# A change to a kernel

A Trainium2 kernel in raw Bass. Each change is traced through the code before it is run; then its result is given, and at the end why.

## The inputs

From the reference program:

~~~python
kernel_name = 'mk_recurrent_d1_jaxref_r8_7c90e2'
_drawn_inputs = setup_inputs
def setup_inputs(seed: int=0):
    np.random.seed(seed)
    _w = jnp.asarray
    def _L0_attn_setup():
        import jax, jax.numpy as jnp
        import numpy as np
        D_MODEL = 256
        NUM_HEADS = 16
        HEAD_DIM = D_MODEL // NUM_HEADS
        SCALE = HEAD_DIM ** (-0.5)
        ALPHA = 1.0
        key = jax.random.key(seed)
        ks = jax.random.split(key, 9)
        B, T = (2, 256)
        s = 0.02
        w = lambda k: jax.random.normal(k, (D_MODEL, D_MODEL), jnp.float32) * s
        b = lambda k: jax.random.normal(k, (D_MODEL,), jnp.float32) * s
        return {'x': jax.random.normal(ks[0], (B, T, D_MODEL), jnp.float32), 'q_w': w(ks[1]), 'q_b': b(ks[2]), 'k_w': w(ks[3]), 'k_b': b(ks[4]), 'v_w': w(ks[5]), 'v_b': b(ks[6]), 'o_w': w(ks[7]), 'o_b': b(ks[8])}
    _L0_attn_in = _L0_attn_setup()
    def _L0_ffn_setup():
        import jax, jax.numpy as jnp
        import numpy as np
        NUM_EXPERTS = 8
        HIDDEN = 256
        INTER = 256
        TOP_K = 2
        key = jax.random.key(seed)
        ks = jax.random.split(key, 7)
        hidden_states = jax.random.normal(ks[0], (4, 256, HIDDEN), dtype=jnp.float32)
        gate_w = jax.random.normal(ks[1], (HIDDEN, NUM_EXPERTS), dtype=jnp.float32) * 0.02
        fc1_w = jax.random.normal(ks[2], (NUM_EXPERTS, HIDDEN, INTER), dtype=jnp.float32) * 0.02
        fc1_b = jnp.zeros((NUM_EXPERTS, INTER), dtype=jnp.float32)
        fc2_w = jax.random.normal(ks[3], (NUM_EXPERTS, INTER, HIDDEN), dtype=jnp.float32) * 0.02
        fc2_b = jnp.zeros((NUM_EXPERTS, HIDDEN), dtype=jnp.float32)
        alpha = jax.random.normal(ks[4], (NUM_EXPERTS,), dtype=jnp.float32)
        return {'hidden_states': hidden_states, 'gate_w': gate_w, 'fc1_w': fc1_w, 'fc1_b': fc1_b, 'fc2_w': fc2_w, 'fc2_b': fc2_b, 'alpha': alpha}
    _L0_ffn_in = _L0_ffn_setup()
    _d = {'L0_attn_x': _L0_attn_in['x'], 'L0_attn_q_w': _L0_attn_in['q_w'], 'L0_attn_q_b': _L0_attn_in['q_b'], 'L0_attn_k_w': _L0_attn_in['k_w'], 'L0_attn_k_b': _L0_attn_in['k_b'], 'L0_attn_v_w': _L0_attn_in['v_w'], 'L0_attn_v_b': _L0_attn_in['v_b'], 'L0_attn_o_w': _L0_attn_in['o_w'], 'L0_attn_o_b': _L0_attn_in['o_b'], 'L0_ffn_gate_w': _L0_ffn_in['gate_w'], 'L0_ffn_fc1_w': _L0_ffn_in['fc1_w'], 'L0_ffn_fc1_b': _L0_ffn_in['fc1_b'], 'L0_ffn_fc2_w': _L0_ffn_in['fc2_w'], 'L0_ffn_fc2_b': _L0_ffn_in['fc2_b'], 'L0_ffn_alpha': _L0_ffn_in['alpha']}
    _x0 = _d['L0_attn_x']
    _d['L0_attn_x'] = jax.random.normal(jax.random.fold_in(jax.random.key(seed), 1), (4, 1024, 256), dtype=_x0.dtype)
    del _x0
    return _d
def setup_inputs(seed=0):
    import zlib
    import numpy as np
    out = dict(_drawn_inputs(seed))
    spreads = {'L0_ffn_fc1_b': (0.0, 0.8), 'L0_ffn_fc2_b': (0.0, 0.8)}
    factors = {'L0_attn_q_w': 8.0,
     'L0_attn_q_b': 8.0,
     'L0_attn_k_w': 8.0,
     'L0_attn_k_b': 8.0,
     'L0_attn_v_w': 8.0,
     'L0_attn_v_b': 8.0,
     'L0_attn_o_w': 8.0,
     'L0_attn_o_b': 8.0,
     'L0_ffn_gate_w': 8.0,
     'L0_ffn_fc1_w': 8.0,
     'L0_ffn_fc2_w': 8.0,
     'L0_ffn_alpha': 8.0}
    for name, (base, spread) in spreads.items():
        noise = np.random.default_rng([zlib.crc32(name.encode()), seed]).standard_normal(out[name].shape)
        drawn = base * np.exp(spread * noise) if base else spread * noise
        out[name] = jnp.asarray(drawn.astype(out[name].dtype))
    for name, factor in factors.items():
        out[name] = (out[name] * factor).astype(out[name].dtype)
    return out
~~~

## The kernel

This version passes the check below. Parts that the changes do not touch are left out, as marked.

~~~python
import concourse.bass as bass
from concourse import mybir
from contextlib import ExitStack
fp32 = mybir.dt.float32
bf16 = mybir.dt.bfloat16
i32 = mybir.dt.int32
ALU = mybir.AluOpType
ACT = mybir.ActivationFunctionType
AX = mybir.AxisListType
P = 128
B, T, D = 4, 1024, 256
H, HD = 16, 16
E = 8
KT = D // P
TB = T // P
NT = B * TB
HQ = 4
NQ = B * H // HQ
QF = HQ * HD
# ... lines 20 to 22 left out
BANK = 512
# ... lines 24 to 27 left out
DECAY_ROWS = (TB - 1) + 2
# ... lines 29 to 31 left out
for ib in range(TB):
    width = P * (ib + 1)
    if width > BANK:
        PIECES += [(ib, 0, h, 1, BANK) for h in range(HQ)]
        width -= BANK
    PIECES += [(ib, P * (ib + 1) - width, h, BANK // width, width) for h in range(0, HQ, BANK // width)]
NP = len(PIECES)
TYPES = [[[(0, h, 0)] for h in range(HQ)]]
for jb in range(1, TB // 2):
    TYPES.append([[(jb, h, 0), (TB - jb, h, T - P * jb)] for h in range(HQ)])
TYPES.append([[(TB // 2, h, 0), (TB // 2, h + 1, T // 2)] for h in range(0, HQ, 2)])
# ... lines 43 to 46 left out
SLOT = {(k, u): HQ * (k % 2) + ((u + 2) % HQ if k == 0 else u) for k, u, _ in UNITS}
NSLOT = 2 * HQ
# ... lines 49 to 60 left out
PADS_ITEM = 24
INVERT_ITEM = 4
def stream(ahead, more=2):
    items = [("piece", ahead, i) for i in range(AHEAD if ahead else 0, NP)]
    items += [("piece", ahead + 1, i) for i in range(AHEAD_OF_MAXIMA)] + [("maxima", ahead, 0)]
# ... lines 66 to 72 stand in the diff
ROUNDS = 4
FIRST_TAIL = 1 + AUG * ROUNDS
LAST_ITEM = PRO + WIN * (NQ - 2) + len(stream(1, more=1))
# ... lines 76 to 81 stand in the diff
assert max(b - a for a, b in zip(MOVES, MOVES[1:])) <= CH
PIECE = 2 * P
A_PIECES = KT * T // PIECE
CT = BANK // P
CHUNKS = 2
assert CHUNKS * CT == TB
PLAIN = 1
# ... lines 89 to 93 left out
PAIRS = TB // 2
assert DEEP == PAIRS
AHEAD_OF_PRODUCT = 2
def rnd_of(n, j):
    return n // CH if isinstance(n, int) else LOOP_ROUND[0] * (STEP // CH) + j // CH
# ... lines 99 to 112 left out
def items_at(i, n):
    steps = 8 * CHUNKS * (B - PLAIN)
    at = 8 * i + n
    count = lambda k: max(0, -(-(k - SKIP) * PRO // (steps - SKIP)))
    return count(at + 1) - count(at)
def is_last(q):
    return isinstance(q, int) and q == NQ - 1
# ... lines 120 to 126 left out
def attention_moe_kernel(nc, x, wqT, wkT, wvT, woT, qb, kb, vb, ob, gate, w1, b1, w2, b2, alpha,
# ... lines 128 to 131 left out
    with ctx:
        def sb(name, shape, dt=fp32):
            return ctx.enter_context(nc.sbuf_tensor(name, shape, dt))
        def sem(name):
            return ctx.enter_context(nc.semaphore(name))
        k_parts = nc.dram_tensor("k_parts", [NSPLIT, NQ * QF, T], bf16).ap()
        q_parts = nc.dram_tensor("q_parts", [NSPLIT, NQ * QF, T], bf16).ap()
        xn_dram = nc.dram_tensor("xn_dram", [B * T, D], fp32).ap()
        a_dram = nc.dram_tensor("a_dram", [B * D, T], fp32).ap()
        sum_dram = nc.dram_tensor("sum_dram", [NQ * HQ, T], fp32).ap()
        inv_dram = nc.dram_tensor("inv_dram", [NQ * HQ, T], fp32).ap()
        slot_dram = nc.dram_tensor("slot_dram", [P * SLOTS, 1], i32).ap()
        xs_dram = nc.dram_tensor("xs_dram", [(SLOTS + E) * P, D], fp32).ap()
        y_dram = nc.dram_tensor("y_dram", [2 * B * T + SLOTS * P, D], fp32).ap()
        xn_t = xn_dram.rearrange("(t p) d -> p t d", p=P)
        xs_t = xs_dram.rearrange("(n p) d -> p n d", p=P)
        a_f = a_dram.rearrange("(b k p) t -> p b k t", k=KT, p=P)
        y_t = y_dram[0:2 * B * T, :].rearrange("(t p k) d -> p t (k d)", p=P, k=2)
        wq_sb = sb("wq_sb", [P, KT, D])
        wk_sb = sb("wk_sb", [P, KT, D])
        wvg_sb = sb("wvg_sb", [P, KT, D + E])
        wo_sb = sb("wo_sb", [P, KT, D])
        qb_sb = sb("qb_sb", [P, KT])
        kb_sb = sb("kb_sb", [P, KT])
        kbs_sb = sb("kbs_sb", [P, KT])
        vb_sb = sb("vb_sb", [P, D])
        ob_sb = sb("ob_sb", [P, D])
        w1_sb = sb("w1_sb", [P, E * KT, D])
        w2_sb = sb("w2_sb", [P, E * KT, D])
        alpha_sb = sb("alpha_sb", [P, E])
        num_sb = sb("num_sb", [P, numbers.shape[1]])
        idf = sb("idf", [P, P])
# ... lines 164 to 167 left out
        v_all = sb("v_all", [P, NQ, TB, QF])
        logits = sb("logits", [P, NT, E])
# ... lines 170 to 189 left out
        xnT = [cut(KT * BANK).rearrange("p (k t) -> p k t", k=KT) for _ in range(CHUNKS)]
# ... lines 191 to 193 left out
        xb = [cut(CT * D).rearrange("p (t d) -> p t d", d=D) for _ in range(CHUNKS)]
        xnb = [cut(CT * D).rearrange("p (t d) -> p t d", d=D) for _ in range(CHUNKS)]
# ... lines 196 to 210 left out
        assert at[0] <= after_probs + 2 * CHUNKS * CT * D
        at[0] = 0
        probs = [cut(T) for _ in range(NSLOT)]
        assert at[0] == after_probs and HQ * T <= last_parts
# ... lines 215 to 220 stand in the diff
        assert at[0] <= ARENA - 2 * E * D
        at[0] = ARENA - 2 * E * D
        b1_sb = cut(E * D).rearrange("p (e n) -> p e n", e=E)
        b2_sb = cut(E * D).rearrange("p (e n) -> p e n", e=E)
# ... lines 225 to 228 left out
        w1_now = [cut(KT * D).rearrange("p (k n) -> p k n", k=KT) for _ in range(2)]
# ... lines 230 to 232 left out
        assert at[0] <= NSLOT * T
# ... lines 234 to 237 left out
        aug = sb("aug", [P, 2 * AUG, HQ, T], bf16)
# ... lines 239 to 242 left out
        a_all = v_all[:, :, :, :].rearrange("p q t f -> p (q t f)").rearrange("p (b k t) -> p b k t", b=B, k=KT)
        v_q = [sb(f"v_q{n}", [P, TB, HQ, 2 * HD]) for n in range(AUG)]
        sums = sb("sums", [P, B, P])
        mxa = sb("mxa", [P, HQ, TB + TB // 2])
        mrest = sb("mrest", [P, HQ, TB])
        msplit = sb("msplit", [P, NSPLIT * TB * HQ], bf16)
        mT = sb("mT", [NSPLIT * TB * HQ, P], bf16)
        stats = sb("stats", [P, CHUNKS, CT, 6])
        mv = sb("mv", [P, CHUNKS, CT, 2])
        veps = sb("veps", [P, CT])
        std = sb("std", [P, CT])
        rstd = sb("rstd", [P, CHUNKS, CT])
        shift = sb("shift", [P, CHUNKS, CT])
        ps = ctx.enter_context(nc.psum_tensor("ps", [P, 8 * BANK], fp32))
        def bank(n, k=1):
            return ps[:, n * BANK:(n + k) * BANK]
        def piece_bank(base, i):
            return bank(((base if isinstance(base, int) else PRO) + i) % PIECE_BANKS)
        def score_bank(q, i):
            return bank(i % 6) if is_last(q) else bank(PIECE_BANKS + i % SCORE_BANKS)
        ident_in = sem("ident_in"); weights_in = sem("weights_in"); consts_in = sem("consts_in")
        bias_ready = sem("bias_ready"); wk_scaled = sem("wk_scaled")
        x_in = [sem(f"x_in{c}") for c in range(CHUNKS)]; rstd_ready = sem("rstd_ready")
        var_ready = sem("var_ready"); std_ready = sem("std_ready"); xn_ready = sem("xn_ready")
        xn_out = [sem(f"xn_out{c}") for c in range(CHUNKS)]
# ... lines 268 to 274 stand in the diff
        gap_ready = sem("gap_ready"); gexp_ready = sem("gexp_ready")
        picked = sem("picked"); counted = sem("counted"); counts_out = sem("counts_out"); shares_ready = sem("shares_ready")
        route_step = sem("route_step"); summed = sem("summed"); bases_ready = sem("bases_ready"); routed = sem("routed")
        zeros_set = sem("zeros_set"); pads_ready = sem("pads_ready"); xs_zero = sem("xs_zero"); table_out = sem("table_out")
        rows_ready = sem("rows_ready"); x_moved = sem("x_moved"); scattered = sem("scattered")
        table_in = sem("table_in")
        moe_w_in = sem("moe_w_in")
        ones_set = sem("ones_set"); vq_ready = sem("vq_ready")
        aug_in = [sem(f"aug_in{n}") for n in range(AUG)]
        piece_done = sem("piece_done"); piece_used = sem("piece_used")
        m_split = sem("m_split"); mT_ready = sem("mT_ready"); m_in = sem("m_in")
        s_done = sem("s_done"); exp_done = sem("exp_done")
        pv_done = sem("pv_done"); o_out = sem("o_out")
        o_stored = sem("o_stored"); sums_in = sem("sums_in"); inverse_ready = sem("inverse_ready")
        inverse_out = sem("inverse_out"); inverse_in = sem("inverse_in"); a_normed = sem("a_normed")
        y_rows_ready = sem("y_rows_ready"); xg_in = [sem(f"xg_in{n}") for n in range(CH)]
        t1_done = sem("t1_done"); xgT_out = sem("xgT_out"); l1_done = sem("l1_done"); h_out = sem("h_out")
        g_done = sem("g_done"); w1_ready = sem("w1_ready"); l2_done = sem("l2_done")
# ... lines 293 to 299 stand in the diff
        e_index = num_sb[:, 0:E]
        at_num = E
        multiples = num_sb[:, at_num:at_num + NT]
        at_num += NT
# ... lines 304 to 310 left out
        def spread(ap, n):
            return bass.AP(ap.tensor, ap.offset, [list(x) for x in ap.ap] + [[0, n]])
        def over(ap, n):
            return bass.AP(ap.tensor, ap.offset, [list(ap.ap[0]), [0, n]] + [list(x) for x in ap.ap[1:]])
        def many_zeros(n):
            return bass.AP(zeros[:, :].tensor, zeros[:, :].offset,
# ... lines 317 to 320 left out
        def _(sp):
            for c in range(CHUNKS):
                sp.sem_inc(parts_out[c], 16 * 4)
                sp.sem_inc(xn_out[c], 16)
            sp.sem_inc(o_stored, 16 * 2 * HQ)
            def load_x_chunk(b, c):
                sp.dma_start(xb[c], x_t[:, bass.ds(TB * b + CT * c, CT), :]).then_inc(x_in[c], 16)
            weights = lambda w: w.rearrange("(k p) n -> p k n", p=P)
            load_x_chunk(0, 0)
            sp.dma_start(idf[:, :], ident_f).then_inc(ident_in, 16)
            loads = {"wk": (wk_sb[:, :, :], weights(wkT)), "wq": (wq_sb[:, :, :], weights(wqT)),
                     "qb": (qb_sb[:, :], qb), "kb": (kb_sb[:, :], kb), "vb": (vb_sb[:, :], vb),
# ... lines 333 to 336 left out
                     "wo": (wo_sb[:, :, :], weights(woT)), "ob": (ob_sb[:, :], ob)}
            for name in WEIGHTS:
                sp.dma_start(*loads[name]).then_inc(weights_in, 16)
            load_x_chunk(0, 1)
# ... lines 341 to 344 left out
                sp.dma_start(q_aug[n][DATA_ROWS:ALL_ROWS], q_rows).then_inc(consts_in, 16)
            sp.dma_start(slot_dram, empty_rows).then_inc(table_out, 16)
            def store_normalised(i, b, c):
                sp.wait_ge(xn_ready, i + 1)
# ... lines 349 to 371 stand in the diff
                rows = slice(HD * (g // 2), HD * (g // 2 + 1))
                aug, src, part = ((k_aug, k_parts, K_PART), (q_aug, q_parts, Q_PART))[g % 2]
                sp.dma_start(aug[n][rows, :, :],
                             src[part[g // 2], bass.ts(q, QF), :].rearrange("(h d) t -> d h t", d=HD)
                             ).then_inc(aug_in[n], 16)
            def load_maxima(q, n):
                sp.wait_ge(mT_ready, q + 1)
                for s in range(NSPLIT):
                    dst = k_aug[n][SCORE_ROWS + s:SCORE_ROWS + s + 1, :, :]
                    rows = mT[s * TB * HQ:(s + 1) * TB * HQ, :]
                    sp.dma_start(dst.rearrange("o h (t i) -> o (h t) i", t=TB), rows).then_inc(m_in, 16)
            def store_quad(q):
                sp.wait_ge(o_out, q + 2)
                for h in range(HQ):
                    row = 2 * HD * h
                    sp.dma_start(a_dram[bass.ds(QF * q + HD * h, HD), :], oT[row:row + HD, :]).then_inc(o_stored, 16)
                    sp.dma_start(sum_dram[bass.ds(HQ * q + h, 1), :].rearrange("o (s w) -> o s w", s=HD),
                                 oT[row + HD:row + HD + 1, :].rearrange("o (s w) -> o s w", s=HD)
                                 ).then_inc(o_stored, 16)
            def of_batches(heads, lo, hi):
                return heads[B * HQ * lo:B * HQ * hi, :].rearrange("(b r) (s w) -> (r s) b w", r=B * HQ, w=P)
            def load_sums(lo, hi):
                sp.wait_ge(o_stored, 16 * 2 * HQ * (HQ * hi + 1))
# ... lines 395 to 398 left out
            def load_inverses(n, b):
# ... lines 400 to 403 left out
                for g in range(per):
                    row = inv_dram[KT * per * b + g:KT * per * b + g + 1, :]
                    sp.dma_start(inverse[HD * g:HD * (g + 1), :, :],
                                 bass.AP(row.tensor, row.offset, [[0, HD], [per * T, KT], [1, T]])
# ... lines 408 to 415 left out
            def window(q, n, also=lambda: None):
                for g in range(2 * len(K_PART)):
                    if g == STORE_AT and q > 0:
                        store_quad(q - 1)
                    if q + 2 < NQ:
                        sp.wait_ge(s_done, NU * q + 1 + PACE * g // 2)
                        load_rows(q + 2, (n + 2) % AUG, g)
                also()
                if q + 1 < NQ:
                    load_maxima(q + 1, (n + 1) % AUG)
            window(0, 0)
            per = E // ROUNDS
            for q in range(1, FIRST_TAIL):
                window(q, q % AUG)
                t, r = (q - 1) // AUG, (q - 1) % AUG
                if r < per:
                    e = per * t + r
                    for dst, src in ((w1_sb, w1), (w2_sb, w2)):
                        sp.dma_start(dst[:, e * KT:(e + 1) * KT, :],
# ... lines 435 to 439 left out
            def prepare_normalising():
                store_inverses(0, 0, B - 1)
                sp.wait_ge(vq_ready, HQ * (B - 1) + 1)
# ... lines 443 to 452 left out
            def load_tile(n, j):
                sp.wait_ge(t1_done, n + 1)
                sp.dma_start(xg[j], xs_dram[bass.ts(n, P), :]).then_inc(xg_in[j], 16)
# ... lines 456 to 458 left out
            def load_x_pair(m):
                sp.dma_start(x_all[:, bass.ts(m, 2), :], x_t[:, bass.ts(m, 2), :]).then_inc(x_all_in, 16)
# ... lines 461 to 497 left out
        def _(pool):
            pool.sem_inc(split_done, 8)
# ... lines 500 to 514 left out
                    chunk(b, c)
            def take_v(q, n):
                nc.gpsimd.tensor_copy(v_q[n][:, :, :, 0:HD],
                                      v_all[:, q, :, :].rearrange("p t (h d) -> p t h d", d=HD)
                                      ).then_inc(vq_ready, 1)
# ... lines 520 to 526 stand in the diff
                step[0] += 1
                ins.then_inc(route_step, 1)
                pool.wait_ge(route_step, step[0])
            def total(dst, src):
                n = src.shape[-1]
                while n > 2:
                    half = (n + 1) // 2
                    after(nc.gpsimd.tensor_tensor(src[:, :, 0:n - half], src[:, :, 0:n - half], src[:, :, half:n],
                                                  ALU.add))
                    n = half
                after(nc.gpsimd.tensor_tensor(dst, src[:, :, 0], src[:, :, 1], ALU.add))
# ... lines 538 to 540 left out
            while by < NT:
                nc.gpsimd.tensor_copy(dst[:, 0:by, :], src[:, 0:by, :])
                after(nc.gpsimd.tensor_tensor(dst[:, by:, :], src[:, by:, :], src[:, 0:NT - by, :], ALU.add))
                src, dst, by = dst, src, 2 * by
            assert src is upto_tile
            pool.sem_inc(summed, 1)
# ... lines 547 to 552 left out
            after(nc.gpsimd.tensor_tensor(dst, dst, ahead_in, ALU.add))
            pool.wait_ge(bases_ready, 1)
            after(nc.gpsimd.tensor_tensor(dst, dst, over(base, NT), ALU.add))
# ... lines 556 to 559 left out
            pool.sem_inc(routed, 1)
            next_v(0, 0)
            def normalise(b, n):
# ... lines 563 to 565 left out
                k, cols = n * PIECE // T, slice(n * PIECE % T, n * PIECE % T + PIECE)
# ... lines 567 to 573 left out
            for e in range(E):
                nc.gpsimd.indirect_dma_start(
                    out=xs_dram, in_=zeros[:, :], in_offset=None,
                    out_offset=bass.IndirectOffsetOnAxis(ap=pad_slot[:, e:e + 1], axis=0)).then_inc(xs_zero, 16)
# ... lines 578 to 580 left out
            for q in range(1, FIRST_TAIL):
# ... lines 582 to 586 left out
                for s in range(count):
                    for k in range(2):
                        pool.wait_ge(exp_done, NU * q + next(between) + SCORE_BANKS + 1)
                        where_to = slot[:, first_tile + s, k:k + 1]
                        nc.gpsimd.indirect_dma_start(
                            out=xs_dram, in_=x_move[:, s, :], in_offset=None,
                            out_offset=bass.IndirectOffsetOnAxis(ap=where_to, axis=0)).then_inc(scattered, 16)
                        pool.wait_ge(exp_done, NU * q + next(between) + SCORE_BANKS + 1)
                        nc.gpsimd.indirect_dma_start(
                            out=slot_dram, in_=y_row[:, first_tile + s, k:k + 1], in_offset=None,
                            out_offset=bass.IndirectOffsetOnAxis(ap=where_to, axis=0)).then_inc(scattered, 16)
# ... lines 598 to 606 left out
            def scatter_outputs(t, also=lambda j: None):
                for j in range(CH):
                    also(j)
                    if not isinstance(t, int) or t > 0:
                        pool.wait_ge(y_stored[j], 16 * t)
                    nc.gpsimd.tensor_copy(y_rows[:, j:j + 1], y_row_of[:, bass.ds(CH * t + j, 1)]).then_inc(y_rows_ready, 1)
                    pool.wait_ge(y_rows_ready, CH * t + j + 1)
                    pool.sem_inc(passed, 1)
                    pool.wait_ge(y_out, CH * t + j + 3)
                    pool.sem_inc(passed, 1)
                    nc.gpsimd.indirect_dma_start(
                        out=y_dram, in_=ysb[j], in_offset=None,
                        out_offset=bass.IndirectOffsetOnAxis(ap=y_rows[:, j:j + 1], axis=0)).then_inc(y_stored[j], 16)
# ... lines 620 to 626 left out
        def _(act):
            act.sem_inc(proj_out, 2)
            act.sem_inc(exp_done, SCORE_BANKS)
            act.sem_inc(o_out, 1)
            act.sem_inc(xgT_out, 2)
            def roots(i):
                act.wait_ge(var_ready, i + 1)
                nc.scalar.activation(std[:, :], veps[:, :], ACT.Sqrt).then_inc(std_ready, 1)
            def take_transposed(i, c, k):
                act.wait_ge(xpose_done, 2 * i + k + 3)
                nc.scalar.activation(xnT[c][:, k, :], bank(6), ACT.Copy).then_inc(xT_ready, 1)
            def normalise(i, b, c):
# ... lines 639 to 641 left out
                act.wait_ge(xn_out[c], 16 * b + 16)
                for t in range(CT):
                    ins = nc.scalar.activation(xnb[c][:, t, :], xb[c][:, t, :], ACT.Identity,
                                               bias=shift[:, c, t:t + 1], scale=rstd[:, c, t:t + 1])
                ins.then_inc(xn_ready, 1)
# ... lines 647 to 652 stand in the diff
                for n, (side, m) in enumerate(SIDES):
                    act.wait_ge(proj_done, 4 * i + n + 1)
                    nc.scalar.activation(parts[c][n][:, 0, :], bank(4 + n % 2), ACT.Identity,
                                         bias=(kbs_sb, qb_sb)[side][:, m:m + 1]).then_inc(first_done, 1)
                    if n > 0:
# ... lines 658 to 668 stand in the diff
            normalise(0, 0, 0)
            for k in range(KT):
                take_transposed(0, 0, k)
            roots(1)
            act.wait_ge(weights_in, 16 * len(WEIGHTS))
            act.wait_ge(bias_ready, 1)
            for b in range(B):
# ... lines 676 to 681 stand in the diff
                act.wait_ge(o_stored, 16 * 2 * HQ * (q + 1))
                act.wait_ge(pv_done, NTY * q + NTY + 3)
                nc.scalar.activation(oT, bank(6, 2), ACT.Copy).then_inc(o_out, 1)
            def window(q, first=False):
                for i in range(NU):
# ... lines 687 to 697 left out
                    nc.scalar.activation(probs[SLOT[k, u]][:, half], score_bank(q, i), ACT.Exp).then_inc(exp_done, 1)
                    if i == EVACUATE and not first:
                        evacuate(q - 1)
                    if i == COUNT_STEP and first:
                        act.wait_ge(gap_ready, 1)
                        nc.scalar.activation(gexp, gap, ACT.Exp).then_inc(gexp_ready, 1)
                        act.wait_ge(counted, 1)
                        for n, dst in enumerate((ahead_in, of_tile)):
                            ins = nc.scalar.activation(dst.rearrange("p t e -> p (t e)"),
                                                       bank(6 + n)[:, 0:NT * E], ACT.Copy)
# ... lines 708 to 712 left out
            def x_evacuate(n, j):
                act.wait_ge(t1_done, n + 1 + CH)
                nc.scalar.activation(xgT[j % CH], bank(j % 2)[:, 0:D], ACT.Copy).then_inc(xgT_out, 1)
# ... lines 716 to 718 left out
            def take_weights(n, j):
                e = act.value_load(tile_expert[0:1, bass.ds(n, 1)], min_val=0, max_val=E - 1)
                if not isinstance(n, int) or n >= 2:
                    act.wait_ge(l1_done, n - 1)
                    act.sem_inc(passed, 1)
                nc.scalar.activation(w1_now[j % 2], w1_sb[:, bass.ds(e * KT, KT), :], ACT.Copy).then_inc(w1_ready, 1)
# ... lines 725 to 727 left out
            nc.scalar.activation(std[:, :], veps[:, :], ACT.Silu)
            def scale_first(m):
# ... lines 730 to 736 left out
                ins.then_inc(y_scaled, 1)
            def silu(m):
                act.wait_ge(gsum_done, m + 1)
                nc.scalar.activation(gsum[m % DEEP], gsum[m % DEEP], ACT.Silu).then_inc(silu_done, 1)
            in_turn(scale_first, silu)
        @block.vector
        def _(dve):
            dve.sem_inc(v_out, 1)
            dve.sem_inc(piece_used, PIECE_BANKS)
            dve.sem_inc(h_out, 2)
            dve.sem_inc(y_out, 2)
            def statistics(i, b, c):
                dve.wait_ge(x_in[c], 16 * b + 16)
                if not isinstance(i, int) or i >= CHUNKS:
                    dve.wait_ge(xn_ready, i - 1)
                for t in range(CT):
# ... lines 753 to 755 left out
                dve.sem_inc(passed, 1)
                for t in range(CT):
# ... lines 758 to 760 left out
                nc.vector.tensor_scalar(veps[:, :], mv[:, c, :, 1], EPS, None, ALU.add).then_inc(var_ready, 1)
            def inverse_roots(i, c):
                dve.wait_ge(std_ready, i + 1)
                nc.vector.reciprocal(rstd[:, c, :], std[:, :]).then_inc(ln_step, 1)
                dve.wait_ge(ln_step, 3 * i + 3)
                nc.vector.scalar_tensor_tensor(shift[:, c, :], mv[:, c, :, 0], -1.0, rstd[:, c, :],
                                               ALU.mult, ALU.mult).then_inc(rstd_ready, 1)
            def rest(i, c, n):
                side, m = SIDES[n]
                dve.wait_ge(first_done, 4 * i + n + 1)
# ... lines 771 to 782 stand in the diff
                for n in range(4):
# ... lines 784 to 790 stand in the diff
                        inverse_roots(i + 2, c)
            mparts = [msplit[:, s * TB * HQ:(s + 1) * TB * HQ].rearrange("p (h t) -> p h t", t=TB)
                      for s in range(NSPLIT)]
            def reduce_piece(s, banks, piece):
# ... lines 795 to 797 left out
                col_ = ib if lo + width == P * (ib + 1) else TB // 2 + ib
                nc.vector.tensor_reduce(mxa[:, h:h + heads, col_], src, AX.X, ALU.max).then_inc(piece_used, 1)
            def split_maxima(q, s):
                dve.wait_ge(piece_used, s + PIECE_BANKS + 1)
                nc.vector.tensor_tensor(mxa[:, :, TB // 2:TB], mxa[:, :, TB // 2:TB], mxa[:, :, TB:],
                                        ALU.max).then_inc(m_step, 1)
                dve.wait_ge(m_step, 4 * q + 1)
                nc.vector.tensor_copy(mparts[0], mxa[:, :, 0:TB]).then_inc(m_step, 1)
                dve.wait_ge(m_step, 4 * q + 2)
                nc.vector.tensor_tensor(mrest[:, :, :], mxa[:, :, 0:TB], mparts[0], ALU.subtract).then_inc(m_step, 1)
# ... lines 808 to 811 left out
            def take_maxima(q, s, banks):
                dve.wait_ge(piece_done, s + 1)
                if not isinstance(q, int) or q > 0:
                    dve.wait_ge(m_in, 48 * q)
                nc.vector.tensor_copy(mT[:, :], banks.bitcast(bf16)[0:NSPLIT * TB * HQ, 0:P]).then_inc(mT_ready, 1)
                dve.wait_ge(mT_ready, q + 1)
                dve.sem_inc(piece_used, 1)
# ... lines 819 to 839 left out
            for b in range(PLAIN):
# ... lines 841 to 849 left out
            for b in range(PLAIN, B):
                for c in range(CHUNKS):
                    chunk(b, c, (B - b) * CHUNKS - c - 1, next_items(CHUNKS * (b - PLAIN) + c))
            dve.wait_ge(consts_in, 16 * NCONST)
            step = [0]
            def after(ins):
                step[0] += 1
                ins.then_inc(gate_step, 1)
                dve.wait_ge(gate_step, step[0])
            dve.wait_ge(v_out, NT + 1)
            for c in range(CHUNKS):
                dve.wait_ge(xn_out[c], 16 * (B + 1))
            index = over(e_index, NT)
            def choose(values, top, chosen):
                after(nc.vector.tensor_reduce(top, values, AX.X, ALU.max))
                after(nc.vector.tensor_tensor(gat[0], values, spread(top, E), ALU.is_lt))
                after(nc.vector.scalar_tensor_tensor(gat[0], gat[0], float(E), index, ALU.mult, ALU.add))
                after(nc.vector.tensor_reduce(where, gat[0], AX.X, ALU.min))
                after(nc.vector.tensor_tensor(chosen, index, spread(where, E), ALU.is_equal))
            choose(logits[:, :, :], best, gat[1])
            after(nc.vector.scalar_tensor_tensor(gat[2], gat[1], NEG, logits[:, :, :], ALU.mult, ALU.add))
            choose(gat[2], second, gat[3])
            nc.vector.tensor_tensor(gap, second, best, ALU.subtract).then_inc(gap_ready, 1)
            after(nc.vector.tensor_tensor(picked_b[:, :, :], gat[1], gat[3], ALU.add))
            dve.sem_inc(picked, 1)
            def place_experts():
                dve.wait_ge(gexp_ready, 1)
                after(nc.vector.tensor_scalar(norm, gexp, 1.0, None, ALU.add))
                after(nc.vector.reciprocal(first, norm))
                after(nc.vector.tensor_tensor(low, gexp, first, ALU.mult))
                dve.sem_inc(shares_ready, 1)
                dve.wait_ge(summed, 1)
                after(nc.vector.tensor_tensor(need, spread(upto_tile[:, NT - 1, :], NT), over(multiples, E), ALU.is_gt))
                after(nc.vector.tensor_reduce(tiles, need, AX.X, ALU.add))
                after(nc.vector.tensor_tensor(ahead, over(tiles, E), is_ahead, ALU.mult))
                after(nc.vector.tensor_reduce(base, ahead, AX.X, ALU.add))
                after(nc.vector.tensor_tensor(upto, base, tiles, ALU.add))
# ... lines 887 to 889 left out
                after(nc.vector.tensor_reduce(expert_f, full, AX.X, ALU.add))
                after(nc.vector.tensor_copy(tile_expert[:, :], expert_f))
                dve.sem_inc(bases_ready, 1)
            def place_pads():
                row = y_row_f[:, 0:1]
                rows_of_all = bass.AP(row.tensor, row.offset, [list(row.ap[0]), [0, E]])
                after(nc.vector.tensor_tensor(pad_f, base, upto_tile[:, NT - 1, :], ALU.add))
                after(nc.vector.scalar_tensor_tensor(pad_f, rows_of_all, 0.5, pad_f, ALU.mult, ALU.add))
                after(nc.vector.tensor_scalar(upto, upto, float(P), None, ALU.mult))
                after(nc.vector.tensor_tensor(upto, pad_f, upto, ALU.is_ge))
                after(nc.vector.tensor_scalar(past, e_index, float(P), float(SLOTS * P), ALU.mult, ALU.add))
                after(nc.vector.scalar_tensor_tensor(past, rows_of_all, 0.5, past, ALU.mult, ALU.add))
# ... lines 902 to 904 left out
            def follow(q, base, items, first=False):
                for i, item in enumerate(items):
# ... lines 907 to 910 left out
                    if i == INVERT_ITEM and isinstance(q, int) and q == NQ - 3:
# ... lines 912 to 914 left out
            for q in range(1, NQ - 1):
                follow(q, PRO + WIN * q, stream(1, more=NQ - 1 - q))
            def h_evacuate(n, j):
                e = dve.value_load(tile_expert[0:1, bass.ds(n, 1)], min_val=0, max_val=E - 1)
                dve.wait_ge(l1_done, n + 1)
# ... lines 920 to 940 stand in the diff
                dve.wait_ge(l2_done, n + 1)
                if not isinstance(n, int) or n >= CH:
                    dve.wait_ge(y_stored[j % CH], 16 * rnd_of(n, j))
                nc.vector.tensor_tensor(ysb[j % CH], bank(6 + j % 2)[:, 0:D], b2_sb[:, e, :], ALU.add).then_inc(y_out, 1)
# ... lines 945 to 948 left out
            def add_second(m):
                j = m % DEEP
                dve.wait_ge(y_scaled, m + 1)
                for i in range(2):
                    part = gsum[j][:, i * D:(i + 1) * D]
                    ins = nc.vector.scalar_tensor_tensor(part, ya[j][:, i, 1, :], weight[:, 2 * m + i, 1:2],
                                                         part, ALU.mult, ALU.add)
                ins.then_inc(gsum_done, 1)
            def product(m):
                j = m % DEEP
                dve.wait_ge(s_proj, m + 1)
# ... lines 960 to 962 left out
                nc.vector.tensor_tensor(so[j], bank(j), gsum[j], ALU.mult).then_inc(sg_done, 1)
            def add_input(m):
                tokens = x_all[:, 2 * m:2 * m + 2, :]
                dve.wait_ge(sg_done, m + 1)
                nc.vector.tensor_tensor(tokens, tokens, so[m % DEEP].rearrange("p (t d) -> p t d", d=D),
                                        ALU.add).then_inc(fin_done, 1)
# ... lines 969 to 977 left out
        def _(pe):
            pe.sem_inc(xpose_done, 2)
            pe.sem_inc(s_done, 1)
            pe.sem_inc(pv_done, 3)
            pe.sem_inc(t1_done, CH)
            def transposes(i, c, k):
                if not isinstance(i, int) or i > 0 or k > 0:
                    pe.wait_ge(xT_ready, 2 * i + k)
                pe.wait_ge(xn_ready, i + 1)
                for t in range(CT):
                    ins = nc.tensor.transpose(bank(6)[:, t * P:(t + 1) * P], xnb[c][:, t, k * P:(k + 1) * P], idf[:, :])
                ins.then_inc(xpose_done, 1)
            def project(i, c, n):
                side, m = SIDES[n]
                pe.wait_ge(xT_ready, 2 * i + 2)
                pe.wait_ge(proj_out, 4 * i + n + 1)
                for k in range(KT):
                    ins = nc.tensor.matmul(bank(4 + n % 2), (wk_sb, wq_sb)[side][:, k, m * P:(m + 1) * P],
                                           xnT[c][:, k, :], start=(k == 0), stop=(k == KT - 1))
# ... lines 997 to 1002 stand in the diff
                ins.then_inc(v_done, 1)
            def chunk(b, c, more=B * CHUNKS, item=lambda n: None):
                i = CHUNKS * b + c
                for n in range(4):
                    project(i, c, n)
                    item(2 * n)
                    if n == 2 and more > 0:
# ... lines 1010 to 1012 left out
                    if n == 2 and more > 0:
                        transposes(i + 1, 1 - c, 1)
            pe.wait_ge(ident_in, 16)
            for k in range(KT):
# ... lines 1017 to 1019 left out
            for b in range(PLAIN):
# ... lines 1021 to 1033 left out
            def send_maxima(q, s, banks):
                pe.wait_ge(m_split, q + 1)
                pe.wait_ge(piece_used, s + 1)
                nc.tensor.transpose(banks.bitcast(bf16)[0:NSPLIT * TB * HQ, 0:P], msplit[:, :],
# ... lines 1038 to 1046 left out
            def half_unit(q, n, i):
# ... lines 1048 to 1055 left out
                for jb, h, col0 in unit:
                    lo, hi = max(begin, col0), min(end, col0 + T - P * jb)
# ... lines 1058 to 1066 left out
            def group_outputs(n, k, jb, c):
                lo, hi = max(P * jb, c * BANK), (c + 1) * BANK
                last = jb == (TB // 2 - 1 if c == 0 else TB // 2)
                for u, unit in enumerate(TYPES[k]):
                    for part, h, col0 in unit:
                        if part == jb:
                            at_ = col0 + lo - P * jb
                            ins = nc.tensor.matmul(ps[2 * HD * h:2 * HD * (h + 1), 6 * BANK + lo:6 * BANK + hi],
                                                   v_q[n][:, jb, h, :], probs[SLOT[k, u]][:, at_:at_ + hi - lo],
# ... lines 1076 to 1088 left out
            def window(q, n, base, items, first=False):
                sent = 0
                pe.wait_ge(m_in, 48 * q + 48)
                for i in range(NU):
                    half_unit(q, n, i)
                    if i == COUNT_STEP and first:
                        pe.wait_ge(picked, 1)
                        for h in range(2):
                            ins = nc.tensor.matmul(bank(6 + h)[:, 0:NT * E], before_sb[:, h * P:(h + 1) * P],
# ... lines 1098 to 1116 left out
            for b in range(PLAIN, B):
                for c in range(CHUNKS):
                    chunk(b, c, (B - b) * CHUNKS - c - 1, next_items(CHUNKS * (b - PLAIN) + c))
# ... lines 1120 to 1122 left out
            for q in range(1, NQ):
                window(q, q % AUG, PRO + WIN * q, stream(1, more=NQ - 1 - q))
# ... lines 1125 to 1130 left out
            def x_transpose(n, j):
                pe.wait_ge(xg_in[j % CH], 16 * rnd_of(n, j) + 16)
                for k in range(KT):
                    ins = nc.tensor.transpose(bank(j % 2)[:, k * P:(k + 1) * P], xg[j % CH][:, k * P:(k + 1) * P],
                                              idf[:, :])
                ins.then_inc(t1_done, 1)
            chosen = {}
            def second_expert(n, j):
                chosen[2] = pe.value_load(tile_expert[0:1, bass.ds(n, 1)], min_val=0, max_val=E - 1)
            def hidden(n, j):
# ... lines 1141 to 1143 left out
                for m in range(KT):
                    for k in range(KT):
                        ins = nc.tensor.matmul(bank(2 + j % 2)[:, m * P:(m + 1) * P],
                                               w1_now[j % 2][:, k, m * P:(m + 1) * P], xgT[j % CH][:, k * P:(k + 1) * P],
                                               start=(k == 0), stop=(k == KT - 1))
                ins.then_inc(l1_done, 1)
            def expert_out(n, j):
# ... lines 1151 to 1156 stand in the diff
                    ins = nc.tensor.matmul(bank(6 + j % 2)[:, 0:D], hid[j % CH][:, k * P:(k + 1) * P],
                                           w2_sb[:, e * KT + k, :], start=(k == 0), stop=(k == KT - 1))
                ins.then_inc(l2_done, 1)
            skewed(pe, ((x_transpose, 3), (hidden, 2), (second_expert, 0), (expert_out, 0)))
            pe.wait_ge(y_out, SLOTS + 2)
            pe.wait_ge(ob_split, NSPLIT)
            for m in range(NT // 2):
# ... lines 1164 to 1167 left out
                nc.tensor.matmul(bank(j), before_sb[:, P:2 * P], ob_rows.rearrange("p h d -> p (h d)"),
                                 start=True, stop=False)
                for i in range(2):
                    for k in range(KT):
                        tokens = slice((2 * j + i) * P, (2 * j + i + 1) * P)
                        ins = nc.tensor.matmul(bank(j)[:, i * D:(i + 1) * D], a_all[:, t, k, tokens],
                                               wo_sb[:, k, :], start=False, stop=(i == 1 and k == KT - 1))
                ins.then_inc(s_proj, 1)
def kernel(**inputs):
# ... lines 1177 to 1184 left out
    pos = np.arange(T)
    tile, within = pos // P, pos % P
    border = np.arange(1, TB)[:, None]
    k_rows = np.concatenate([(tile[None] >= border).astype(np.float32), -within[None], np.ones((1, T))])
    q_rows = np.concatenate([-P * (tile[None] < border).astype(np.float32), np.ones((1, T)), within[None],
                             -np.ones((NSPLIT, T))])
    heads = lambda a: np.ascontiguousarray(np.broadcast_to(a[:, None, :], (a.shape[0], HQ, T))).astype(bf)
# ... lines 1192 to 1197 left out
    args = {
        "x": block_("L0_attn_x"),
        "wqT": block_("L0_attn_q_w").T,
        "wkT": block_("L0_attn_k_w").T,
        "wvT": block_("L0_attn_v_w").T,
        "woT": block_("L0_attn_o_w").T,
        "qb": block_("L0_attn_q_b").reshape(KT, P).T,
        "kb": block_("L0_attn_k_b").reshape(KT, P).T,
# ... lines 1206 to 1209 left out
        "b1": np.broadcast_to(block_("L0_ffn_fc1_b").reshape(E, KT, P).transpose(2, 0, 1)[..., None],
                              (P, E, KT, P)).reshape(P, E, D),
# ... lines 1212 to 1217 left out
        "mask_negT": np.where(low.T, 0.0, NEG).astype(bf),
# ... lines 1219 to 1222 left out
        "empty_rows": (2 * B * T + np.arange(SLOTS * P, dtype=np.int32))[:, None],
# ... lines 1224 to 1230 left out
    out = nc.dram_tensor("out", (B, T, D), fp32, kind="ExternalOutput").ap()
# ... lines 1232 to 1234 left out
~~~

## The check

Each version is built for the chip and then run in the instruction-level simulator with its race detector on. The run must end, and the outputs must be finite and agree with the reference within bounds. A version can fail by a data race, a semaphore race, a deadlock, NaN or inf, wrong values, a read of memory that it has not written, or a refusal by the build. The simulator fills memory that was never written with NaN and refuses most reads of bytes that still belong to an earlier tile.

## Change 1, to the kernel above

~~~diff
--- before.py
+++ after.py
@@ -66,7 +66,7 @@
     items += [("piece", ahead + 1, i) for i in range(AHEAD_OF_MAXIMA, AHEAD)]
     return [item for item in items if item[1] <= more]
 PRO = len(stream(0))
-SKIP = 12
+SKIP = 16
 WIN = len(stream(1))
 assert WIN % PIECE_BANKS == 0 and NU % SCORE_BANKS == 0 and WIN == NU + len(EXTRA_ITEM)
 AUG = 3
@@ -76,6 +76,7 @@
 SLOTS = (2 * B * T + E * (P - 1)) // P
 SLOTS += -SLOTS % 8
 CH = 4
+TURN_BIAS = 1
 STEP = 2 * CH
 STRAIGHT = 3 * STEP
 MOVES = [NT * r // (AUG * ROUNDS) for r in range(AUG * ROUNDS + 1)]
@@ -215,6 +216,7 @@
         oT = cut(T)
         ob_rows = oT[:, 0:D].bitcast(bf16).rearrange("p (h d) -> p h d", h=2)
         ob_rest = oT[:, D:2 * D]
+        vb_wide = probs[NSLOT - 1][:, T - D:T]
         ob_parts = oT[:, 2 * D:2 * D + NSPLIT * D // 2].bitcast(bf16).rearrange("p (s d) -> p s d", s=NSPLIT)
         inverse = cut(KT * T).rearrange("p (k t) -> p k t", k=KT)
         x_move = cut(CH * D).rearrange("p (t d) -> p t d", d=D)
@@ -268,7 +270,7 @@
         xpose_done = sem("xpose_done"); xT_ready = sem("xT_ready")
         proj_done = sem("proj_done"); first_done = sem("first_done"); proj_out = sem("proj_out"); split_done = sem("split_done")
         parts_out = [sem(f"parts_out{c}") for c in range(CHUNKS)]
-        v_done = sem("v_done"); v_out = sem("v_out")
+        v_done = sem("v_done"); v_out = sem("v_out"); v_copied = sem("v_copied")
         ln_step = sem("ln_step"); split_step = sem("split_step"); gate_step = sem("gate_step")
         m_step = sem("m_step")
         passed = sem("passed")
@@ -293,7 +295,7 @@
         y_out = sem("y_out"); y_stored = [sem(f"y_stored{n}") for n in range(CH)]
         x_all_in = sem("x_all_in"); a_in = [sem(f"a_in{b}") for b in range(B)]
         ya_in = [sem(f"ya_in{n}") for n in range(DEEP)]
-        ob_step = sem("ob_step"); ob_split = sem("ob_split"); s_proj = sem("s_proj"); y_scaled = sem("y_scaled")
+        vb_turned = sem("vb_turned"); vb_out = sem("vb_out"); vb_done = sem("vb_done"); ob_step = sem("ob_step"); ob_split = sem("ob_split"); s_proj = sem("s_proj"); y_scaled = sem("y_scaled")
         gsum_done = sem("gsum_done"); silu_done = sem("silu_done"); sg_done = sem("sg_done")
         fin_done = sem("fin_done"); stored = sem("stored")
         SIDES = [(side, m) for side in range(2) for m in range(KT)]
@@ -349,23 +351,26 @@
                 sp.dma_start(xn_t[:, bass.ds(TB * b + CT * c, CT), :], xnb[c]).then_inc(xn_out[c], 16)
             def chunk(b, c, more):
                 i = CHUNKS * b + c
+                if more == 0:
+                    load_maxima(0, 0)
                 for n, (side, m) in enumerate(SIDES):
                     sp.wait_ge(split_done, 4 * i + n + 9)
                     dst = (k_parts, q_parts)[side]
                     sp.dma_start(dst[:, bass.ds(b * D + m * P, P), c * BANK:(c + 1) * BANK].rearrange("s p t -> p s t"),
                                  parts[c][n]).then_inc(parts_out[c], 16)
-                    if n == 2 and more == 0:
-                        load_maxima(0, 0)
-                    if n == 0 and more > 0:
-                        store_normalised(i + 1, b + c, 1 - c)
-                        if more > 2:
-                            load_x_chunk(b + c + 1, 1 - c)
-                    if b == PLAIN:
-                        if c == 0 and n == 0:
+                    if b == PLAIN and c == 0 and n < 2:
+                        if n == 0:
                             for half in range(CHUNKS):
                                 sp.wait_ge(parts_out[half], 16 * 4 * (PLAIN + 1))
+                        for g in range(6 * n, 6 * n + 6):
+                            load_rows(0, 0, g)
+                    if n == 0 and more > 2:
+                        load_x_chunk(b + c + 1, 1 - c)
+                    if n == (1 if b == PLAIN and c == 0 else 0) and more > 0:
+                        store_normalised(i + 1, b + c, 1 - c)
+                    if b == PLAIN + 1 and c == 0:
                         for g in range(3 * n, 3 * n + 3):
-                            load_rows(c, c, g)
+                            load_rows(1, 1, g)
             store_normalised(0, 0, 0)
             load_x_chunk(1, 0)
             def load_rows(q, n, g):
@@ -520,7 +525,7 @@
             def next_v(q, n):
                 pool.wait_ge(pv_done, NTY * q + 3)
                 take_v(q + 1, (n + 1) % AUG)
-            pool.wait_ge(v_out, NT + 1)
+            pool.wait_ge(v_copied, NT)
             take_v(0, 0)
             step = [0]
             def after(ins):
@@ -647,6 +652,10 @@
             def second_part(i, n):
                 act.wait_ge(proj_out, 4 * i + n + 3)
                 nc.scalar.activation(parts[i % CHUNKS][n][:, 1, :], whole[i % CHUNKS][n], ACT.Copy).then_inc(split_step, 1)
+            def take_values(i, b, c, t):
+                act.wait_ge(v_done, 4 * i + t + 1)
+                nc.scalar.activation(v_all[:, bass.ts(b, HQ), CT * c + t, :],
+                                     bank(7)[:, 0:D].rearrange("p (g f) -> p g f", f=QF), ACT.Copy).then_inc(v_copied, 1)
             def chunk(b, c, more):
                 i = CHUNKS * b + c
                 act.wait_ge(parts_out[c], 64 * b + 64)
@@ -658,11 +667,13 @@
                         second_part(i, n - 1)
                     elif i > 0:
                         second_part(i - 1, 3)
+                    if n == 2 and more > 0:
+                        take_transposed(i + 1, 1 - c, 0)
+                    take_values(i, b, c, n)
                     if n == 0 and more > 0:
                         normalise(i + 1, b + c, 1 - c)
                     if n == 2 and more > 0:
-                        for k in range(KT):
-                            take_transposed(i + 1, 1 - c, k)
+                        take_transposed(i + 1, 1 - c, 1)
                         if more > 1:
                             roots(i + 2)
             roots(0)
@@ -676,6 +687,7 @@
                 for c in range(CHUNKS):
                     chunk(b, c, (B - b) * CHUNKS - c - 1)
             second_part(B * CHUNKS - 1, 3)
+            nc.scalar.activation(std[:, :], veps[:, :], ACT.Exp)
             act.wait_ge(parts_out[0], 16 * 4 * (B + 1))
             def evacuate(q):
                 act.wait_ge(routed, 1)
@@ -771,12 +783,9 @@
                 dve.wait_ge(split_done, 4 * i + n + 1)
                 nc.vector.scalar_tensor_tensor(whole[c][n], bank(4 + n % 2), (kbs_sb, qb_sb)[side][:, m:m + 1],
                                                parts[c][n][:, 0, :], ALU.add, ALU.subtract).then_inc(proj_out, 1)
-            def take_values(i, b, c, t):
+            def take_logits(i, b, c, t):
                 dve.wait_ge(v_done, 4 * i + t + 1)
                 at_ = CT * c + t
-                nc.vector.tensor_tensor(v_all[:, bass.ts(b, HQ), at_, :],
-                                        bank(7)[:, 0:D].rearrange("p (g f) -> p g f", f=QF),
-                                        vb_sb[:, :].rearrange("p (g f) -> p g f", f=QF), ALU.add)
                 nc.vector.tensor_copy(logits[:, TB * b + at_, :], bank(7)[:, D:D + E]).then_inc(v_out, 1)
             def chunk(b, c, more, item=lambda n: None):
                 i = CHUNKS * b + c
@@ -784,7 +793,7 @@
                     item(2 * n)
                     rest(i, c, n)
                     item(2 * n + 1)
-                    take_values(i, b, c, n)
+                    take_logits(i, b, c, n)
                     if n == 1 and more > 1:
                         statistics(i + 2, b + 1, c)
                     if n == 3 and more > 1:
@@ -920,21 +929,27 @@
                 nc.vector.tensor_tensor(hid[j % CH], bank(2 + j % 2)[:, 0:D], b1_sb[:, e, :], ALU.add).then_inc(h_out, 1)
             def split_output_bias():
                 dve.wait_ge(o_stored, 16 * 2 * HQ * (NQ + 1))
+                dve.wait_ge(vb_done, 1)
+                nc.vector.tensor_tensor(ob_sb[:, :], ob_sb[:, :], bank(5)[:, 0:D], ALU.add).then_inc(ob_step, 1)
                 nc.vector.memset(ob_rows, 0.0).then_inc(ob_step, 1)
+                dve.wait_ge(ob_step, 2)
                 nc.vector.tensor_copy(ob_parts[:, 0, :], ob_sb[:, :]).then_inc(ob_step, 1)
-                dve.wait_ge(ob_step, 2)
+                dve.wait_ge(ob_step, 3)
                 nc.vector.tensor_tensor(ob_rest, ob_sb[:, :], ob_parts[:, 0, :], ALU.subtract).then_inc(ob_step, 1)
-                dve.wait_ge(ob_step, 3)
+                dve.wait_ge(ob_step, 4)
                 nc.vector.tensor_copy(ob_parts[:, 1, :], ob_rest).then_inc(ob_step, 1)
-                dve.wait_ge(ob_step, 4)
+                dve.wait_ge(ob_step, 5)
                 nc.vector.tensor_tensor(ob_parts[:, 2, :], ob_rest, ob_parts[:, 1, :], ALU.subtract).then_inc(ob_step, 1)
-                dve.wait_ge(ob_step, 5)
+                dve.wait_ge(ob_step, 6)
                 for s in range(NSPLIT):
                     row = slice(32 * s, 32 * s + 1)
                     nc.vector.tensor_copy(ob_rows[row, :, :], over(ob_parts[row, s, :], 2)).then_inc(ob_split, 1)
             def y_evacuate(n, j):
                 if isinstance(n, int) and n == 11:
                     invert_sums(1, B - 1, B)
+                if isinstance(n, int) and n == TURN_BIAS + 2:
+                    dve.wait_ge(vb_turned, 1)
+                    nc.vector.tensor_copy(vb_wide, bank(4)[:, 0:D]).then_inc(vb_out, 1)
                 if isinstance(n, int) and n == STEP - 1:
                     split_output_bias()
                 e = dve.value_load(tile_expert[0:1, bass.ds(n, 1)], min_val=0, max_val=E - 1)
@@ -997,6 +1012,7 @@
                 ins.then_inc(proj_done, 1)
             def values(i, c, t):
                 pe.wait_ge(v_out, 4 * i + t + 1)
+                pe.wait_ge(v_copied, 4 * i + t)
                 for k in range(KT):
                     ins = nc.tensor.matmul(bank(7)[:, 0:D + E], xnT[c][:, k, t * P:(t + 1) * P], wvg_sb[:, k, :],
                                            start=(k == 0), stop=(k == KT - 1))
@@ -1151,6 +1167,16 @@
                 e = chosen[2]
                 if isinstance(n, int) and n == 0:
                     pe.wait_ge(o_out, NQ + 1)
+                if isinstance(n, int) and n == TURN_BIAS:
+                    for k in range(KT):
+                        ins = nc.tensor.transpose(bank(4)[:, k * P:(k + 1) * P], vb_sb[:, k * P:(k + 1) * P], idf[:, :])
+                    ins.then_inc(vb_turned, 1)
+                if isinstance(n, int) and n == TURN_BIAS + 4:
+                    pe.wait_ge(vb_out, 1)
+                    for k in range(KT):
+                        ins = nc.tensor.matmul(bank(5)[:, 0:D], vb_wide[:, k * P:(k + 1) * P], wo_sb[:, k, :],
+                                               start=(k == 0), stop=(k == KT - 1))
+                    ins.then_inc(vb_done, 1)
                 pe.wait_ge(g_done, n + 1)
                 pe.wait_ge(y_out, n + 1)
                 for k in range(KT):
~~~

### Trace

1. The hunks in order:
- `SKIP` goes from 12 to 16: the item schedule used by PE and DVE.
- `TURN_BIAS = 1` is new.
- `vb_wide` is the last D columns of `probs[NSLOT - 1]`.
- New semaphores: `v_copied`, `vb_turned`, `vb_out`, `vb_done`.
- SP `chunk`: `load_maxima(0, 0)` moves to the head of the last chunk. `load_rows` moves to b=1 c=0 (quad 0) and b=2 c=0 (quad 1). `load_x_chunk` moves before `store_normalised`.
- Pool waits `v_copied` NT instead of `v_out`.
- ACT: new `take_values` (bank 7 to `v_all`), `take_transposed` split around it, and a dummy `Exp` into `std`.
- DVE: `take_values` becomes `take_logits`, without the bias add.
- DVE: `split_output_bias` adds bank 5 to `ob_sb` and renumbers `ob_step`. `y_evacuate` copies bank 4 to `vb_wide`.
- PE: `values` also waits `v_copied`. `expert_out` transposes `vb_sb` into bank 4 and multiplies by `wo_sb` into bank 5.

2. Algebra. Without its bias, v gives a = sum(p v)/sum(p). The bias was constant over keys, so the normalised output loses exactly vb, and the projection loses vb @ Wo. `vb_sb` was added with tokens on partitions, so each partition holds the same row. The transpose of block k gives row d constant at vb[128k+d]. As stationary operand, `vb_wide[:, k*P:(k+1)*P]` against `wo_sb[:, k, :]` yields sum_d vb[d] Wo[d, n] on all 128 rows. That is added to `ob_sb` before the split. `a_all` and `wo_sb` use the same d order. `logits` never took vb. Values agree.

3. `SKIP`. Steps are 8*2*3 = 48. The first item falls at at=16, chunk (2,0); `count(48)` is still PRO. Summing PIECES by ib gives 1+2+4+4+5+6+8+8 = 38 pieces, plus a few more items, over 32 steps, so one or two per step. PE and DVE use the same function, so their order still matches.

4. `load_rows`. At (1,0), n=0 loads g 0..5 and n=1 loads g 6..11, so all 12 come before chunk (2,0). Can `parts_out[0]` reach 16*4*2 = 128 using the b=1 store just issued? ACT's chunk (1,0) starts with `act.wait_ge(parts_out[c], 64 * b + 64)` = 128, and that store needs ACT's parts. The b=0 stores have therefore landed first. Quad 1 loads at (2,0), n=0..3, g 0..11; its pieces come only late in the stream. Closed.

5. `load_x_chunk(b + c + 1, 1 - c)` now precedes the `xn_ready` wait of `store_normalised(i + 1, ...)`. Does the load overwrite `xb[1-c]` while ACT `normalise(i+1)` reads it? SP has first waited `split_done` >= 4i+9, which with the initial 8 means chunk i, n=0 is split. The Pool lines of the split are left out, but the stored `parts[c][0]` includes part 1, which ACT writes in `second_part(i, 0)`. ACT issues that at n=1, after `normalise(i+1)` at the end of n=0. The Trainium skill calls ScalarE's queue strict FIFO, and the increment is on the completed activation. DVE's statistics precede `rstd_ready`, so they precede normalise. The load is ordered.

6. `load_maxima` at the head of chunk (3,1) blocks SP until `mT_ready` 1. Does anything before that maximum need SP? ACT's `parts_out[1]` wait is 64*3+64 = 256 = initial 64 plus three earlier batches. The xn store for this chunk was issued in chunk (3,0). Rows for quads 0 and 1 are loaded. Pool and DVE in this chunk wait on nothing SP still holds. No cycle shows.

7. ACT/PE order at n=2. PE: transposes k=0, then `values(2)` in the omitted middle or near it, then transposes k=1, which needs `xT_ready` 2(i+1)+1. ACT: `take_transposed` k=0, `take_values(2)`, `take_transposed` k=1. This fits. At n=0, `take_values(0)` needs `v_done`, which PE issues without needing the next normalise. `values(i, t)` needs `v_copied` 4i+t: first trip 0, at i=4 t=1 17, last 31. ACT supplies t increments before the (t+1)th wait. No deadlock.

8. Bank 7 readers. ACT: `bank(7)[:, 0:D]` after `v_done` 4i+t+1. DVE: `bank(7)[:, D:D+E]` after the same value. Nothing orders the two with each other. The bytes are disjoint and both are reads, so no value depends on their order, and PE's rewrite waits for both. Yet the Trainium skill's PSUM page says that ScalarE and VectorE reading one bank and quadrant at once raise a collision on hardware, reads included. ACT reaches its wait after `second_part`, DVE after `rest` and an item, so overlap is possible. Before the change DVE alone read the bank. Whether the simulator's detector counts read against read is not settled by the printed lines. This stays open as the main hazard.

9. Later use of bank 7. In window 0 the PE count matmul waits `picked`, which no longer covers ACT's read. PE's scores there reuse banks after `exp_done`, and those exponentials follow `take_values` in ACT order. Pool's copy feeding `vq_ready` follows `v_copied` 32. `COUNT_STEP`'s value is left out; any step past the first score-bank reuse is covered.

10. Dummy `Exp`: `std` was last read by DVE's reciprocal, which precedes `rstd_ready` and ACT's last normalise. `veps` holds a finite variance. Fine.

11. Bias path. PE at n=1 follows `pe.wait_ge(o_out, NQ + 1)` at n=0, so the last quad's scores in banks 0..5 and the reads of `probs` are over. Banks 0-3, 6 and 7 serve the experts; 4 and 5 are free. DVE at n=3 waits `vb_turned` and writes `vb_wide`; PE at n=5 waits `vb_out`; DVE at n=7 waits `vb_done`. PE's `expert_out(5)` needs `y_out` 6, which is tile 3's evacuation, so no cycle. All these n are ints, since `STRAIGHT` = 24. Each DVE operation has one PSUM input.

12. Does `vb_wide` overlap an expert buffer? The asserts bound those at `NSLOT * T`, but the cuts in lines 225 to 237 are partly left out, so this cannot be totalled.

13. `ob_step`: add 1, memset 2, wait 2, copy 3, wait 3, subtract 4, wait 4, copy 5, wait 5, subtract 6, wait 6. All are from DVE, so the counts fit.

14. Forecast: the early `load_x_chunk` was the riskiest new write, and `second_part` following normalise on ACT closes it. What remains is the concurrent read of bank 7, which counts only if read-read bank conflicts are checked, and the unseen room for `vb_wide`. A pass is more likely than a bank conflict.

Verdict before the run: it passes the check (chance of passing: 66 in 100).

### Result

The version failed with a data race.

~~~text
PsumBankConflict: PSUM bank conflict (core 0): Activation READ(ps) and the earlier DVE READ(ps) both use PSUM bank 7, partitions 0-31, and nothing orders them: the earlier instruction is DVE instruction #26 and engine Activation is only synchronized with DVE instructions through #22.
Prior Instruction I-4916 : DVE TensorCopy wait:S[v_done]>=1 out=[dt.float32@logits_set:[[256, 128], [1, 8]]] in=[dt.float32@ps_set+3840:[[4096, 128], [1, 8]]]  update:S[v_out]++1
Current Instruction I-2162 : ACT Activation wait:S[v_done]>=1 out=[dt.float32@v_all_set:[[8192, 128], [512, 4], [1, 64]]] in=[dt.float32@ps_set+3584:[[4096, 128], [1, 256]], 0, 1, 0] func=ActivationFunctionType.Copy  update:S[v_copied]++1
~~~

## Trying a fix

Step 8 found it. DVE instruction #26, the `logits` copy at `ps`+3840, and the Activation into `v_all` at `ps`+3584 both read bank 7 after `v_done`, while Activation is synchronized with DVE only through #22. `take_logits` needs a wait on `v_copied`.

~~~diff
--- before.py
+++ after.py
@@ -786,4 +786,5 @@
             def take_logits(i, b, c, t):
                 dve.wait_ge(v_done, 4 * i + t + 1)
+                dve.wait_ge(v_copied, 4 * i + t + 1)
                 at_ = CT * c + t
                 nc.vector.tensor_copy(logits[:, TB * b + at_, :], bank(7)[:, D:D + E]).then_inc(v_out, 1)
~~~

Each DVE read of bank 7 now follows ACT's read of the same tile, and ACT's next read follows it through `v_out`, PE's `values` and `v_done`. ACT reaches `take_values` for tile t needing only DVE's `rest` of the tile before, so no cycle appears. The next `v_copied` increment is ordered after the DVE wait. The unseen space for `vb_wide` and the moved loads could still hide a second fault, but a pass is more likely. Chance of passing: 77 in 100.

The patched version passed the check.

The run confirms that the added `v_copied` wait closes the conflict; the patched version was not run on a chip. It cures the fault and gives up the overlap of the two reads; what follows the `logits` copy in DVE's queue now also waits for ACT's read; `values` now waits for `v_copied` redundantly, since `v_out` covers it. The forecast's "needing only DVE's `rest` of the tile before" is false: `roots(i + 2)`, before the fourth tile, waits for `var_ready`, which `statistics` raised earlier.

## Why change 1 failed

The rule is in the Trainium skill's PSUM page: ScalarE and VectorE reads of one bank and quadrant at the same time collide, at disjoint columns too. Colliding readers there mostly got wrong data and the run ended with an error, so a run on the chip would go wrong when the reads overlap (not run). Before change 1, both reads stood in DVE's own `take_values`, so one engine's queue protected them.

The trace in hindsight. Step 8 found the pair and the rule, then let it go: "Whether the simulator's detector counts read against read is not settled by the printed lines." Step 14 took that doubt as a reason to favour a pass.

The check's text names data races without saying whether a PSUM bank conflict counts as one; the result shows that it does. The PSUM page states that reads against reads raise the error, so the doubt deserved less weight. Step 8's "no value depends on their order" also sits badly with that page, since colliding reads return wrong data. The lack of any wait between ACT and DVE after `v_done` was printed and certain on every schedule.

Step 3's "one or two per step" rests on `PRO`, which depends on `AHEAD`, not printed; the 38 pieces hold for the printed loop. Step 12 raised `vb_wide` as an open question, not a fault; the patch does not touch it, and the patched version passed. Step 6's 256 for `parts_out` and step 11's `y_out` 6 hold.

To carry over. When a change moves one of two evacuations of a PSUM bank to another engine, look for waits that order the two reads, directly or through other engines: a shared producer semaphore and disjoint columns do not keep ScalarE and VectorE apart in one bank and quadrant.
